# A change to a kernel

A Trainium2 kernel in raw Bass. Each change is traced through the code before it is run; then its result is given, and at the end why.

## The inputs

The reference program's inputs, by name, type and shape:

~~~text
x: float32 [8, 256, 256]
ctx_1024: float32 [8, 77, 256]
L0_attn_W_qkv: float32 [256, 768]
L0_attn_W_proj: float32 [256, 256]
L0_attn_b_proj: float32 [256]
L0_xattn_wq: float32 [256, 256]
L0_xattn_bq: float32 [256]
L0_xattn_wk: float32 [256, 256]
L0_xattn_bk: float32 [256]
L0_xattn_wv: float32 [256, 256]
L0_xattn_bv: float32 [256]
L0_xattn_wo: float32 [256, 256]
L0_xattn_bo: float32 [256]
L0_ffn_Wg: float32 [8, 256]
L0_ffn_W1: float32 [8, 682, 256]
L0_ffn_W2: float32 [8, 682, 256]
L0_ffn_W3: float32 [8, 256, 682]
L1_attn_ln_gamma: float32 [256]
L1_attn_ln_beta: float32 [256]
L1_attn_Wq: float32 [256, 1024]
L1_attn_Wk: float32 [256, 1024]
L1_attn_Wv: float32 [256, 1024]
L1_attn_Wo: float32 [1024, 256]
L1_xattn_Wv: float32 [16, 16]
L1_xattn_Wk: float32 [16, 16]
L1_xattn_Wq: float32 [16, 16]
L1_xattn_Wo: float32 [256, 256]
L1_xattn_bo: float32 [256]
L1_ffn_Wr: float32 [8, 256]
L1_ffn_W1: float32 [8, 1024, 256]
L1_ffn_b1: float32 [8, 1024]
L1_ffn_W2: float32 [8, 256, 1024]
L1_ffn_b2: float32 [8, 256]
~~~

## The kernel

This version passes the check below. Parts that the changes do not touch are left out, as marked.

~~~python
from contextlib import ExitStack
import concourse.bass as bass
from concourse import mybir
P = 128
ALU = mybir.AluOpType
ACT = mybir.ActivationFunctionType
AX = mybir.AxisListType
F32 = mybir.dt.float32
BF16 = mybir.dt.bfloat16
I32 = mybir.dt.int32
U32 = mybir.dt.uint32
B, S, D = 8, 256, 256
SC = 77
HEADS = 16
QT_N = S // P
DT = D // P
TILES = B * QT_N
# ... lines 18 to 21 left out
HALF_WINDOW = 64
MASKED = -1.0e30
EXPERTS = 8
TOP = 2
# ... lines 26 to 31 stand in the diff
              wq=None, wk=None, wv=None, wo=None, bq=None, bk=None, bv=None, bo=None,
              ctx_dram=None, x_landed=(), w_landed=(), route=None,
              other_loads=None, pending=None):
    X, ident, identb, neg_half, eps = env["X"], env["ident"], env["identb"], env["neg_half"], env["eps"]
# ... lines 36 to 47 left out
    NG = HEADS // HG
    UG = HG // G
    GP = dv // dh
    NT = NG // GP
    NF_OUT = NT + 1
# ... lines 53 to 69 left out
    NF, NK = len(fev), len(kev)
# ... lines 71 to 85 left out
    with ExitStack() as stack:
        def sb(n, shape, dt=F32):
            return stack.enter_context(nc.sbuf_tensor(f"{name}_{n}", shape, dt))
        used = []
        def sem(n):
            used.append(nc.alloc_semaphore(f"{name}_{n}"))
            return used[-1]
# ... lines 93 to 95 left out
        RING = 1 if route else 2
# ... lines 97 to 120 left out
        stats_done, var_done, rstd_done, xn_done = sem("stats"), sem("var"), sem("rstd"), sem("xn")
        ctx_landed = [sem("ctx0"), sem("ctx1")] if cross else None
        front_done, front_free = sem("front_done"), sem("front_free")
        keys_done, keys_free = sem("keys_done"), sem("keys_free")
        scores_done, max_done = sem("scores"), sem("max")
        exp_done, rtot_done, norm_done = sem("exp"), sem("rtot"), sem("norm")
        turned, turned_free = sem("turned"), [sem("turned_free0"), sem("turned_free1")]
        out_done, out_free = sem("out_done"), sem("out_free")
        init_done = sem("init")
        INITS = (2 if dh == 16 else 0) + (NB if windowed else 0)
        NO = NG + 1
        bias_done, veps_done, carried = sem("bias"), sem("veps"), sem("carried")
# ... lines 133 to 139 stand in the diff
            counts = sb("counts", [P, 2, QT_N, EXPERTS])
            place, picked = sb("place", [P, QT_N, EXPERTS]), sb("picked", [P, TOP, QT_N, EXPERTS])
            slot_f, slot_i = sb("slot_f", [P, TOP, QT_N]), sb("slot_i", [P, 2, QT_N, TOP], I32)
            apart, odds, first_gate = sb("apart", [P, QT_N]), sb("odds", [P, QT_N]), sb("first_gate", [P, QT_N])
            r_carrier = sb("r_carrier", [P, 1])
            r_carried, r_copied = sem("r_carried"), sem("r_copied")
            r_cell = sb("r_cell", [P, 1])
            r_init = sem("r_init")
            r_link = sem("r_link")
            r_var_done, r_veps_done, r_rstd_done, r_xn_done = (sem(n) for n in ("r_var", "r_veps", "r_rstd", "r_xn"))
            r_filled, r_emptied = sem("r_filled"), sem("r_emptied")
            both_done, apart_done, odds_done = sem("both"), sem("apart"), sem("odds")
            slot_done, scattered = sem("slot"), [sem("scattered0"), sem("scattered1")]
            LINKS = 15
# ... lines 154 to 162 left out
        def run(step, front, tail, eng):
            front(-1, 0)
            for i in range(NU - LOOK, NU):
                step("first", -1, 1, i)
            def batch(kind, b, par):
                for i in range(NU):
                    if kind != "last":
                        front(b, 1 - par, i)
                    step(kind, b, par, i)
            batch("start", 0, 0)
            with eng.Fori(0, B // 2 - 1) as pair:
                for par in (1, 0):
                    batch("mid", pair * 2 + 2 - par, par)
            batch("last", B - 1, 1)
            tail(B - 1, 1)
        with nc.Block() as block:
# ... lines 179 to 194 left out
            def _(eng):
                if not cross:
                    if other_loads:
                        other_loads(eng)
                    return
                def load(b, par, i):
                    if i is not None and i != 0:
                        return
                    if i is not None:
                        eng.wait_ge(front_done, count(NF, b - 1, f_at[("ct", 0)]))
                    eng.dma_start(ctx_in[0:SC, par, :], ctx_dram[bass.ds(b + 1, 1)].rearrange("a s d -> (a s) d")
                                  ).then_inc(ctx_landed[par], 16)
# ... lines 207 to 213 stand in the diff
                    for s, n in ((r_link, LINKS), (r_var_done, 1), (r_xn_done, 1), (r_copied, 3), (both_done, 1), (apart_done, 1), (slot_done, 1)):
                        eng.sem_inc(s, n)
                for s, n in ((stats_done, QT_N), (var_done, 1), (xn_done, QT_N), (keys_free, NK),
                             (max_done, NU), (rtot_done, NU),
                             (turned_free[1], NU // 2)):
                    eng.sem_inc(s, n)
                eng.sem_inc(out_free, 1)
# ... lines 221 to 323 left out
                def route_step(b, par, i):
# ... lines 325 to 327 left out
                    def linked(ins):
                        ins.then_inc(r_link, 1)
                        eng.wait_ge(r_link, count(LINKS, b, links[0]))
                        links[0] += 1
                    def carry(j):
                        eng.wait_ge(r_copied, count(3, b, j - 1))
                        eng.tensor_copy(r_carrier[:, :], eps[:, 0:1]).then_inc(r_copied, 1)
                    if i == 1:
                        eng.wait_ge(out_free, count(NF_OUT, b, NT))
# ... lines 337 to 343 left out
                        ins.then_inc(r_var_done, 1)
                    elif i == 2:
# ... lines 346 to 352 stand in the diff
                        eng.wait_ge(r_emptied, count(3, b, 1))
                        carry(2)
                        for q in range(QT_N):
                            ins = eng.max(top[:, q, :], logits[:, q, :])
                        linked(ins)
                        eng.tensor_tensor(apart[:, :], top[:, :, 1], top[:, :, 0], ALU.subtract).then_inc(apart_done, 1)
# ... lines 359 to 364 stand in the diff
                                                    index_f[:, :, k].unsqueeze(2).to_broadcast([P, QT_N, EXPERTS]), ALU.is_equal)
                        linked(ins)
                        eng.tensor_tensor(both[:, :, :], chosen[:, 0, :, :], chosen[:, 1, :, :], ALU.add).then_inc(both_done, 1)
# ... lines 368 to 374 stand in the diff
                        linked(eng.tensor_tensor(gate[:, :, 1], first_gate[:, :], odds[:, :], ALU.mult))
                        assert links[0] == 8
                    elif i == 7:
                        taken = route["taken"]
                        eng.wait_ge(r_emptied, count(3, b, 2))
                        for q in range(QT_N):
                            linked(eng.tensor_tensor(place[:, q, :], counts[:, 0, q, :], taken[:, :], ALU.add))
                            linked(eng.tensor_tensor(taken[:, :], counts[:, 1, q, :], taken[:, :], ALU.add))
                        linked(eng.tensor_tensor(picked[:, :, :, :], chosen[:, :, :, :],
# ... lines 384 to 390 stand in the diff
                        eng.sem_inc(slot_done, 1)
                def totals(nb, j):
# ... lines 393 to 395 left out
                def add_projection(b):
# ... lines 397 to 400 left out
                    eng.tensor_tensor(xb, xb, ps_o[:, :].rearrange("p (q d) -> p q d", q=QT_N), ALU.add
                                      ).then_inc(out_free, 1)
                def tail(b, par):
                    add_projection(b)
                    for i in range(NU):
                        route_step(b, par, i)
                    if route:
                        route["list_blocks"](eng)
# ... lines 409 to 508 left out
                def tail(b, par):
                    group_out(b, NG - 1)
                    for i in range(NU):
                        route_step(b, i)
# ... lines 513 to 584 left out
                def tail(b, par):
                    if route:
                        for i in range(NU):
                            route_step(b, par, i)
                        for j in range(QT_N * TOP):
                            send(b, par, j)
                        eng.wait_ge(scattered[0], B // 2 * 64 + 16)
                        eng.wait_ge(scattered[1], (B // 2 + 1) * 64)
                run(step, front, tail, eng)
            @block.tensor
            def _(eng):
# ... lines 596 to 760 left out
                def tail(b, par):
                    values(b, par, NG - 1)
                    projection(b)
                    for i in range(NU):
                        route_step(b, par, i)
                def projection(b):
                    eng.wait_ge(out_free, count(NF_OUT, b, NT - 1))
                    for q in range(QT_N):
                        for g in range(NT):
                            ins = eng.matmul(ps_o[:, q * D:(q + 1) * D], o_t[:, g, q * P:(q + 1) * P], wo[:, g, :],
                                             start=(g == 0), stop=(g == NT - 1))
                    ins.then_inc(out_done, 1)
# ... lines 773 to 779 stand in the diff
    PAIRS = HEADS // 2
    RING = 6
# ... lines 782 to 788 left out
    at = {ev: g for g, ev in enumerate(events)}
    on_scalar = [e[0] in "xq" for _, e in events]
    with ExitStack() as stack:
        def sb(n, shape, dt=F32):
            return stack.enter_context(nc.sbuf_tensor(f"{name}_{n}", shape, dt))
        used = []
        def sem(n):
            used.append(nc.alloc_semaphore(f"{name}_{n}"))
            return used[-1]
# ... lines 798 to 812 left out
        made = sem("made")
        taken_scalar, taken_vector = sem("taken_scalar"), sem("taken_vector")
        scores_done, max_done, exp_done = sem("scores"), sem("max"), sem("exp")
        rtot_done, norm_done, turned = sem("rtot"), sem("norm"), sem("turned")
        even_out, odd_out = sem("even_out"), sem("odd_out")
        values_done, o_out = sem("values"), sem("o_out")
        projected, added = sem("projected"), sem("added")
        def taken(eng, g):
# ... lines 821 to 826 left out
        steps = [(b, p) for b in range(B) for p in range(PAIRS)]
        def ahead(b, p, n):
# ... lines 829 to 840 stand in the diff
                        eng.wait_ge(stats_done, (b + 1) * QT_N)
                        for q in range(QT_N):
                            ins = eng.bn_aggr(mv[:, q, :], stats[:, q, :])
                        ins.then_inc(var_done, 1)
                    else:
                        eng.wait_ge(rstd_done, b + 1)
                        if b:
                            eng.wait_ge(made, at[b - 1, "x"] + 1)
# ... lines 849 to 851 left out
                def take(nb, e):
# ... lines 853 to 855 left out
                    eng.wait_ge(made, g + 1)
# ... lines 857 to 864 left out
                def maxima(b, p):
                    for k in range(2):
# ... lines 867 to 869 left out
                        eng.tensor_reduce(nmax[:, j % RING, :], src, AX.X, ALU.max, negate=True).then_inc(max_done, 1)
# ... lines 871 to 874 left out
                def add_projection(b):
                    eng.wait_ge(projected, b + 1)
# ... lines 877 to 884 stand in the diff
                        norm(b, part)
# ... lines 886 to 889 left out
                norm(1, 2)
# ... lines 891 to 897 stand in the diff
                        maxima(*ahead(b, p, 2))
# ... lines 899 to 901 left out
                    if b < B - 1:
                        for e in PLAN.get(p, []):
# ... lines 904 to 912 stand in the diff
            @block.scalar
            def _(eng):
                def take(nb, e):
# ... lines 916 to 918 left out
                    eng.wait_ge(made, g + 1)
# ... lines 920 to 962 left out
            def _(eng):
                def spread(b):
                    eng.wait_ge(var_done, b + 1)
                    eng.tensor_tensor(veps[:, :], mv[:, :, 1], eps[:, 0:QT_N], ALU.add).then_inc(veps_done, 1)
                    eng.wait_ge(veps_done, b + 1)
                    eng.tensor_tensor(rstd[:, :], veps[:, :], neg_half[:, 0:QT_N], ALU.pow).then_inc(rstd_done, 1)
                def normalise(b, p):
                    j = b * HEADS + 2 * p
                    eng.wait_ge(rtot_done, nth(b, p))
                    v = prob[:, j % RING:j % RING + 2, :, :].rearrange("p h q s -> p (h q) s")
# ... lines 973 to 988 stand in the diff
            def _(eng):
                for s, v in w_landed:
# ... lines 991 to 1087 left out
MAX_BLOCKS = TILES * TOP + EXPERTS
ROWS = TABLE_BLOCKS * P
LISTED = MAX_BLOCKS + 2
def expert_weights(nc, stack, name, columns, tiles, wa, wd, b1=None, b2=None):
    def sb(n, shape):
        return stack.enter_context(nc.sbuf_tensor(f"{name}_{n}", shape, F32))
    w = dict(up=[sb(f"w_up{i}", [P, DT, columns]) for i in range(2)],
             down=[sb(f"w_down{i}", [P, tiles, D]) for i in range(2)],
             b_up=[sb(f"b_up{i}", [P, tiles]) for i in range(2)] if b1 is not None else None,
             b_down=[sb(f"b_down{i}", [P, D]) for i in range(2)] if b1 is not None else None,
             landed=[nc.alloc_semaphore(f"{name}_weights{i}") for i in range(2)], loads=4 if b1 is not None else 2)
    def load(eng, e, par):
        landed = w["landed"][par]
        def one(d):
            return d[bass.ds(e, 1)].rearrange("a r c -> (a r) c")
        eng.dma_start(w["up"][par][:, :, :], one(wa).rearrange("(c p) h -> p c h", p=P)).then_inc(landed, 16)
        eng.dma_start(w["down"][par][:, :, :], one(wd).rearrange("(k p) d -> p k d", p=P)).then_inc(landed, 16)
        if b1 is not None:
            eng.dma_start(w["b_up"][par][:, :], one(b1)).then_inc(landed, 16)
# ... lines 1107 to 1132 stand in the diff
    blocks_i = tb("blocks_i", [P, EXPERTS], I32)
    base_i = tb("base_i", [P, EXPERTS + 1], I32)
    list_i = tb("list_i", [P, LISTED], I32)
# ... lines 1136 to 1140 left out
    link_v = nc.alloc_semaphore(f"{name}_link_v")
    def compute(eng):
        n = [0]
        def linked(ins):
            n[0] += 1
            ins.then_inc(link_v, 1)
            eng.wait_ge(link_v, n[0])
        linked(eng.tensor_tensor(tokens[:, :], route["taken"][:, :], env["regions"][:, :], ALU.subtract))
# ... lines 1149 to 1154 left out
        linked(eng.tensor_tensor_scan(cum_f[:, 1:EXPERTS + 1], env["ones"][:, 0:EXPERTS], blocks_f[:, :], 0.0,
                                      ALU.mult, ALU.add))
# ... lines 1157 to 1159 left out
        linked(eng.tensor_tensor(past[:, :, :], env["numbers"][:, 0:LISTED].unsqueeze(2).to_broadcast(shape),
                                 cum_f[:, 1:EXPERTS].unsqueeze(1).to_broadcast(shape), ALU.is_ge))
# ... lines 1162 to 1164 left out
        eng.tensor_tensor(list_i[:, :], list_f[:, :], env["numbers"][:, 0:LISTED], ALU.add)
    route["list_blocks"] = compute
    return dict(blocks=blocks_i, base=base_i, list=list_i, sems=[link_v])
# ... lines 1168 to 1173 left out
def moe(nc, name, env, gated, weights, listed, route=None):
# ... lines 1175 to 1177 left out
    used = list(listed["sems"])
    def sem(n):
        used.append(nc.alloc_semaphore(f"{name}_{n}"))
        return used[-1]
# ... lines 1182 to 1187 left out
    with ExitStack() as inner:
        def tb(n, shape, dt=F32):
            return inner.enter_context(nc.sbuf_tensor(f"{name}_{n}", shape, dt))
        table = route["table"]
        blocks_i, base_i, list_i = listed["blocks"], listed["base"], listed["list"]
        rows_landed, y_stored = sem("rows_landed"), sem("y_stored")
        ps_h = inner.enter_context(nc.psum_tensor(f"{name}_ps_h", [P, CHUNKS, 512], F32))
        ps_y = inner.enter_context(nc.psum_tensor(f"{name}_ps_y", [P, 512], F32))
# ... lines 1196 to 1202 stand in the diff
        y = tb("y", [P, D])
        rows_turned, rows_ready = sem("rows_turned"), sem("rows_ready")
        up_done, mid_done, hid_done = sem("up"), sem("mid"), sem("hid")
        down_done, y_done = sem("down"), sem("y")
        cleared, through = sem("cleared"), sem("through")
        def experts_loop(eng, body, after=None):
            def experts(pair):
                for par in range(2):
                    e = pair * 2 + par
                    count_e = eng.value_load(blocks_i[0:1, bass.ds(e, 1)], min_val=1, max_val=TILES)
                    base_e = eng.value_load(base_i[0:1, bass.ds(e, 1)], min_val=0, max_val=MAX_BLOCKS)
# ... lines 1214 to 1220 stand in the diff
            with eng.Fori(0, last if after else last + 1) as pair:
                experts(pair)
            if after:
                experts(last)
# ... lines 1225 to 1249 stand in the diff
                    eng.sem_inc(s, n)
                def turn_rows(n):
                    eng.wait_ge(rows_landed, (n + 1) * 16)
# ... lines 1253 to 1263 left out
                def down(n, par, c):
                    eng.wait_ge(hid_done, count(CHUNKS, n, c))
                    if c == 0:
                        eng.wait_ge(y_done, count(1, n - 1, 0))
# ... lines 1268 to 1270 left out
                    if c == CHUNKS - 1:
                        ins.then_inc(down_done, 1)
# ... lines 1273 to 1279 stand in the diff
                        up(n, par, c)
                    turn_rows(n + 1)
                    for c in range(CHUNKS):
                        down(n, par, c)
                experts_loop(eng, body)
            @block.scalar
            def _(eng):
                eng.preload_act_table(ACT.Silu if gated else ACT.Gelu)
                eng.sem_inc(rows_ready, 1)
                eng.sem_inc(mid_done if gated else hid_done, CHUNKS)
                def rows_out(n):
                    eng.wait_ge(rows_turned, count(1, n, 0))
# ... lines 1292 to 1298 stand in the diff
                            eng.wait_ge(hid_done, count(CHUNKS, n - 1, c))
                            if c < 2:
                                ins = eng.activation(mid[:, c, :], ps_h[:, c, 0:2 * P], ACT.Silu)
                            else:
                                eng.activation(mid[:, c, 0:P], ps_h[:, c, 0:P], ACT.Silu)
                                ins = eng.activation(mid[0:GATED_TAIL, c, P:2 * P],
                                                     ps_h[TAIL_AT:TAIL_AT + GATED_TAIL, c, P:2 * P], ACT.Silu)
                            ins.then_inc(mid_done, 1)
                    else:
                        eng.wait_ge(weights_landed[par], (pair + 1) * (16 * n_w))
                        eng.wait_ge(down_done, count(1, n - 1, 0))
                        for c in range(CHUNKS):
                            eng.wait_ge(up_done, count(CHUNKS, n, c))
                            for k in range(2):
                                ins = eng.activation(hid[:, c, k * P:(k + 1) * P], ps_h[:, c, k * P:(k + 1) * P], ACT.Gelu,
                                                     bias=b_up[par][:, 2 * c + k:2 * c + k + 1])
                            ins.then_inc(hid_done, 1)
                    rows_out(n + 1)
                experts_loop(eng, body)
            @block.vector
            def _(eng):
                if gated:
                    eng.sem_inc(hid_done, CHUNKS)
# ... lines 1322 to 1327 stand in the diff
                        ins = eng.tensor_tensor(hid[:, c, :], mid[:, c, :], ps_h[:, c, 2 * P:4 * P], ALU.mult)
                    else:
                        eng.tensor_tensor(hid[:, c, 0:P], mid[:, c, 0:P], ps_h[:, c, 2 * P:3 * P], ALU.mult)
# ... lines 1331 to 1349 stand in the diff
OUT_NAME = "out_0_dram"
def decoder(nc, a):
    with ExitStack() as stack:
        def sb(n, shape, dt=F32):
            return stack.enter_context(nc.sbuf_tensor(n, shape, dt))
        def sem(n):
            return nc.alloc_semaphore(n)
        X = sb("X", [P, TILES, D])
# ... lines 1358 to 1360 left out
        neg_half, eps = sb("neg_half", [P, QT_N]), sb("eps", [P, QT_N])
        env = dict(X=X, ident=ident, identb=identb, hmask16=hmask16, hmask64=hmask64, wmask=wmask, neg_half=neg_half, eps=eps)
# ... lines 1363 to 1371 stand in the diff
        wo1, bo1, bv1 = sb("wo1", [P, DT, D]), sb("bo1", [P, D]), sb("bv1", [P, D])
        bq1, bq1s, bk1 = sb("bq1", [P, DT]), sb("bq1s", [P, DT]), sb("bk1", [P, DT])
        wr0, wr1 = sb("wr0", [P, DT, EXPERTS]), sb("wr1", [P, DT, EXPERTS])
        wq3, wk3, wv3 = sb("wq3", [P, DT, D]), sb("wk3", [P, DT, D]), sb("wv3", [P, DT, D])
        wo3, bo3 = sb("wo3", [P, DT, D]), sb("bo3", [P, D])
        wq2, wk2, wv2, wo2 = sb("wq2", [P, DT, 1024]), sb("wk2", [P, DT, 1024]), sb("wv2", [P, DT, 1024]), sb("wo2", [P, 8, D])
        w2_landed = sem("w2_landed")
        gamma, beta = sb("gamma", [P, DT]), sb("beta", [P, DT])
# ... lines 1380 to 1389 stand in the diff
            @block.vector
            def _(eng):
                for m in (wq3, wk3, wv3):
                    eng.memset(m[:, :, :], 0.0).then_inc(cleared, 1)
                eng.memset(zero[:, :, :], 0.0).then_inc(cleared, 1)
            @block.gpsimd
            def _(eng):
                n = [0]
                def linked(ins):
                    n[0] += 1
                    ins.then_inc(consts, 1)
                    eng.wait_ge(consts, n[0])
# ... lines 1402 to 1405 left out
                for m, w in ((hmask16, 16), (hmask64, 64)):
                    linked(eng.memset(m[:, :], 1.0))
                    linked(eng.affine_select(out=m[:, :], in_=m[:, :], compare_op=ALU.is_ge, fill=0.0, base=0,
                                             pattern=[[-w, P // w]], channel_multiplier=1))
                    linked(eng.affine_select(out=m[:, :], in_=m[:, :], compare_op=ALU.is_ge, fill=0.0, base=w - 1,
                                             pattern=[[w, P // w]], channel_multiplier=-1))
                linked(eng.memset(wmask[:, :, :], 0.0))
                for q in range(QT_N):
                    apart = q * (P - HALF_WINDOW)
                    m = wmask[:, q, :]
                    for sign in (1, -1):
                        linked(eng.affine_select(out=m, in_=m, compare_op=ALU.is_ge, fill=MASKED,
                                                 base=HALF_WINDOW - sign * apart, pattern=[[sign, S - HALF_WINDOW]],
                                                 channel_multiplier=-sign))
                linked(eng.memset(neg_half[:, :], -0.5))
                linked(eng.memset(eps[:, :], LN_EPS))
                linked(eng.memset(ones[:, :], 1.0))
                linked(eng.affine_select(out=before[:, :], in_=ones[:, :], compare_op=ALU.is_gt, fill=0.0,
# ... lines 1424 to 1429 stand in the diff
            @block.scalar
            def _(eng):
                for dst, w in ((wq0, "wq0"), (wk0, "wk0"), (wv0, "wv0"), (wo0, "wo0")):
                    eng.dma_start(dst[:, :, :], tiled(a[w])).then_inc(w0_landed, 16)
                eng.dma_start(bo0[:, :], a["bo0"].unsqueeze(0).to_broadcast([P, D])).then_inc(w0_landed, 16)
            @block.sync
            def _(eng):
                eng.dma_start(X[:, 0:QT_N, :], x_v[:, 0:QT_N, :]).then_inc(x_first, 16)
                eng.dma_start(X[:, QT_N:TILES, :], x_v[:, QT_N:TILES, :]).then_inc(x_rest, 16)
        def later_loads(eng):
            def column(dst, v, s):
                eng.dma_start(dst[:, :], v.rearrange("(t p) -> p t", p=P), allow_slow_non_contiguous=True).then_inc(s, 16)
            def row(dst, v, s):
                eng.dma_start(dst[:, :], v.unsqueeze(0).to_broadcast([P, D])).then_inc(s, 16)
# ... lines 1444 to 1447 left out
            row(bv1, a["bv1"], w1_landed)
            row(bo1, a["bo1"], w1_landed)
# ... lines 1450 to 1456 stand in the diff
            column(gamma, a["gamma"], ln_landed)
            column(beta, a["beta"], ln_landed)
            for dst, w in ((wq3, "wq3"), (wk3, "wk3"), (wv3, "wv3")):
                for h in range(HEADS):
                    r = h % 8 * 16
                    eng.dma_start(dst[r:r + 16, h // 8, h * 16:(h + 1) * 16], a[w]).then_inc(w3_landed, 16)
# ... lines 1463 to 1470 stand in the diff
            @block.scalar
            def _(eng):
                eng.wait_ge(w1_landed, W1)
                eng.activation(bq1s[:, :], bq1[:, :], ACT.Copy, scale=16 ** -0.5).then_inc(bias_scaled, 1)
                eng.wait_ge(bias_scaled, 1)
# ... lines 1476 to 1480 left out
        with ExitStack() as inner:
            weights = expert_weights(nc, inner, "L0f", GATED_COLUMNS, GATED_TILES, a["w12_0"], a["w3_0"])
            listed = block_list(nc, inner, "L0r", env, routes[0])
            attention(nc, "L0x", env, dh=16, cross=True, q_scale=16 ** -0.5, wq=wq1, wk=wk1, wv=wv1, wo=wo1, bq=bq1s,
# ... lines 1485 to 1496 stand in the diff
            attention(nc, "L1x", env, dh=16, cross=True, q_scale=D ** -0.5, wq=wq3, wk=wk3, wv=wv3, wo=wo3, bo=bo3,
# ... lines 1498 to 1520 stand in the diff
    from concourse.bass_utils import run_bass_kernel_spmd
    i = {k: np.asarray(v) for k, v in inputs.items()}
# ... lines 1523 to 1525 left out
    for at, tail_at, w in ((0, TAIL_AT, i["L0_ffn_W1"]), (full, 0, i["L0_ffn_W2"])):
# ... lines 1527 to 1554 left out
~~~

## The check

Each version is built for the chip and then run in the instruction-level simulator with its race detector on. The run must end, and the outputs must be finite and agree with the reference within bounds. A version can fail by a data race, a semaphore race, a deadlock, NaN or inf, wrong values, a read of memory that it has not written, or a refusal by the build. The simulator fills memory that was never written with NaN and refuses most reads of bytes that still belong to an earlier tile. The race detector takes semaphore waits and drains, with what follows from them, as order. Queue order serves between TensorE's matmuls and transposes, except in the row-tile case below; on another engine it does not order a compute instruction's write after an earlier compute instruction's read, whatever the distance. It also counts as data races, when nothing orders them, two engines on one PSUM bank and 32-partition quadrant, reads included; two matmuls from different row tiles of one tiling mode into one bank and quadrant; and two Pool instructions in which different Q7 cores both read or both write the same 16 partitions, the cores being counted from each operand's start partition. A wait on an engine's compute instruction covers its earlier compute instructions. Most reads of SBUF or PSUM bytes last written under another tensor's name are refused, padding included.

## Change 1, to the kernel above

~~~diff
--- before.py
+++ after.py
@@ -26,6 +26,8 @@
 REGION = TILES
 SPARES = QT_N * TOP + 1
 TABLE_BLOCKS = EXPERTS * REGION + SPARES
+TOKENS = B * S
+TOKEN, GATE, FIRST_EXPERT, ROW = D, D + 1, D + 3, D + 4
 def count(per_batch, b, j):
     return (b + 1) * per_batch + j + 1
 def attention(nc, name, env, dh, windowed=False, cross=False, affine=None, q_scale=1.0,
@@ -133,7 +135,7 @@
         if route:
             r_stats, r_mv = sb("r_stats", [P, QT_N, 6]), sb("r_mv", [P, QT_N, 2])
             r_veps, r_rstd = sb("r_veps", [P, QT_N]), sb("r_rstd", [P, QT_N])
-            xr, xr_t = sb("xr", [P, 2, QT_N, D]), sb("xr_t", [P, DT, S])
+            xr, xr_t = sb("xr", [P, 2, QT_N, ROW]), sb("xr_t", [P, DT, S])
             logits, top = sb("logits", [P, QT_N, EXPERTS]), sb("top", [P, QT_N, 8])
             index, index_f = sb("index", [P, QT_N, 8], U32), sb("index_f", [P, QT_N, TOP])
             chosen, both = sb("chosen", [P, TOP, QT_N, EXPERTS]), sb("both", [P, QT_N, EXPERTS])
@@ -207,7 +209,16 @@
                 def step(kind, b, par, i):
                     if kind == "start" and i == 1 and other_loads:
                         other_loads(eng)
-                run(step, lambda b, par, i=None: load(b, par, i), lambda b, par: None, eng)
+                    if route and kind in ("mid", "last") and i == 2:
+                        keep(b - 1)
+                def keep(b):
+                    eng.wait_ge(out_free, count(NF_OUT, b, NT))
+                    eng.dma_start(route["sums"].rearrange("(t p) d -> p t d", p=P)[:, bass.ds(b * QT_N, QT_N), :],
+                                  X[:, bass.ds(b * QT_N, QT_N), :]).then_inc(route["kept"], 16)
+                def tail(b, par):
+                    if route:
+                        keep(b)
+                run(step, lambda b, par, i=None: load(b, par, i), tail, eng)
             @block.vector
             def _(eng):
                 if route:
@@ -346,7 +357,7 @@
                         eng.wait_ge(r_rstd_done, count(1, b, 0))
                         eng.wait_ge(scattered[par], 32 * (b - par) + (64 if par else 16))
                         for q in range(QT_N):
-                            ins = eng.tensor_scalar(xr[:, par, q, :], X[:, bass.ds(b * QT_N + q, 1), :].rearrange("p a d -> p (a d)"),
+                            ins = eng.tensor_scalar(xr[:, par, q, 0:D], X[:, bass.ds(b * QT_N + q, 1), :].rearrange("p a d -> p (a d)"),
                                                     r_mv[:, q, 0:1], r_rstd[:, q:q + 1], ALU.subtract, ALU.mult)
                         ins.then_inc(r_xn_done, 1)
                     elif i == 5:
@@ -359,6 +370,8 @@
                         for q in range(QT_N):
                             ins = eng.max_index(index[:, q, :], top[:, q, :], logits[:, q, :])
                         linked(ins)
+                        eng.tensor_copy(xr[:, par, :, FIRST_EXPERT], index[:, :, 0])
+                        eng.tensor_copy(xr[:, par, :, TOKEN], route["from_end"][:, bass.ds(b * QT_N, QT_N)])
                         linked(eng.tensor_copy(index_f[:, :, :], index[:, :, 0:TOP]))
                         for k in range(TOP):
                             ins = eng.tensor_tensor(chosen[:, k, :, :], route["experts"][:, :].unsqueeze(1).to_broadcast([P, QT_N, EXPERTS]),
@@ -368,7 +381,7 @@
                         assert links[0] == 5
                     elif i == 6:
                         eng.wait_ge(odds_done, count(1, b, 0))
-                        gate = route["gate"][:, bass.ds(b * QT_N, QT_N), :]
+                        gate = xr[:, par, :, GATE:GATE + TOP]
                         linked(eng.tensor_scalar(first_gate[:, :], odds[:, :], 1.0, None, ALU.add))
                         linked(eng.reciprocal(first_gate[:, :], first_gate[:, :]))
                         eng.tensor_copy(gate[:, :, 0], first_gate[:, :])
@@ -384,7 +397,6 @@
                                                  place[:, :, :].unsqueeze(1).to_broadcast([P, TOP, QT_N, EXPERTS]), ALU.mult))
                         linked(eng.tensor_reduce(slot_f[:, :, :], picked[:, :, :, :], AX.X, ALU.add))
                         by_token = slot_f[:, :, :].rearrange("p k t -> p t k")
-                        eng.tensor_copy(route["slot"][:, bass.ds(b * QT_N, QT_N), :], by_token)
                         eng.wait_ge(scattered[par], 32 * (b - par) + (64 if par else 16))
                         linked(eng.tensor_copy(slot_i[:, par, :, :], by_token))
                         assert links[0] == LINKS
@@ -773,7 +785,7 @@
                 run(step, front, tail, eng)
         nc.clear_and_free_semaphores(used)
         nc.all_engine_barrier()
-def attention_wide(nc, name, env, wq, wk, wv, wo, affine, q_scale, w_landed, pending):
+def attention_wide(nc, name, env, wq, wk, wv, wo, affine, q_scale, w_landed, x_dram, x_back):
     X, ident, neg_half, eps = env["X"], env["ident"], env["neg_half"], env["eps"]
     gamma, beta = affine
     DH = 64
@@ -829,12 +841,16 @@
             i = b * PAIRS + p + n
             return steps[i] if i < len(steps) else None
         with nc.Block() as block:
+            @block.sync
+            def _(eng):
+                for b in range(B):
+                    eng.dma_start(X[:, b * QT_N:(b + 1) * QT_N, :], x_dram[:, b * QT_N:(b + 1) * QT_N, :]).then_inc(x_back[b], 16)
             @block.vector
             def _(eng):
                 def norm(b, part):
                     tiles = range(b * QT_N, (b + 1) * QT_N)
                     if part == 0:
-                        eng.wait_ge(pending["added"], (b + 1) * QT_N)
+                        eng.wait_ge(x_back[b], 16)
                         for q, t in enumerate(tiles):
                             eng.bn_stats(stats[:, q, :], X[:, t, :]).then_inc(stats_done, 1)
                     elif part == 1:
@@ -877,8 +893,6 @@
                     xb = X[:, b * QT_N:(b + 1) * QT_N, :]
                     eng.tensor_tensor(xb, xb, ps_o[:, :].rearrange("p (q d) -> p q d", q=QT_N), ALU.add).then_inc(added, 1)
                 for b in range(2):
-                    for t in range(b * QT_N, (b + 1) * QT_N):
-                        pending["add"](eng, t)
                     for part in range(3):
                         if part == 2 and b == 1:
                             break
@@ -891,7 +905,7 @@
                 for e in FIRST_REST:
                     take(0, e)
                 totals(0, 0)
-                for i, (b, p) in enumerate(steps):
+                for b, p in steps:
                     if ahead(b, p, 1):
                         totals(*ahead(b, p, 1))
                     if ahead(b, p, 2):
@@ -904,9 +918,6 @@
                             take(b + 1, e)
                     if p == PROJECT_AT and b:
                         add_projection(b - 1)
-                    t = 2 * QT_N + i - 1
-                    if 2 * QT_N <= t < TILES:
-                        pending["add"](eng, t)
                     if b + 2 < B and p in (4, 5, 6):
                         norm(b + 2, p - 4)
                 add_projection(B - 1)
@@ -973,16 +984,11 @@
                     r = rtot[:, j % RING:j % RING + 2, :].rearrange("p h q -> p (h q)")
                     eng.tensor_tensor(v, v, r.unsqueeze(2).to_broadcast([P, 2 * QT_N, S]), ALU.mult).then_inc(norm_done, 1)
                 for b in range(2):
-                    for t in range(b * QT_N, (b + 1) * QT_N):
-                        pending["gather"](eng, t)
-                for b in range(2):
                     spread(b)
                 normalise(0, 0)
-                for i, (b, p) in enumerate(steps):
+                for b, p in steps:
                     if ahead(b, p, 1):
                         normalise(*ahead(b, p, 1))
-                    if 2 * QT_N + i < TILES:
-                        pending["gather"](eng, 2 * QT_N + i)
                     if b + 2 < B and p == 5:
                         spread(b + 2)
             @block.tensor
@@ -1107,26 +1113,6 @@
             eng.dma_start(w["b_down"][par][:, :], b2[bass.ds(e, 1), :].to_broadcast([P, D])).then_inc(landed, 16)
     w["load"] = load
     return w
-def combination(nc, stack, name, X, route):
-    gate, slot, table = route["gate"], route["slot"], route["table"]
-    ring = 2 * QT_N
-    got = stack.enter_context(nc.sbuf_tensor(f"{name}_got", [P, ring, TOP, D], F32))
-    gathered = [nc.alloc_semaphore(f"{name}_gathered{i}") for i in range(ring)]
-    first_added, added = nc.alloc_semaphore(f"{name}_first_added"), nc.alloc_semaphore(f"{name}_added")
-    def gather(eng, t):
-        if t >= ring:
-            eng.wait_ge(added, t - ring + 1)
-        for k in range(TOP):
-            eng.indirect_dma_start(got[:, t % ring, k, :], None, table,
-                                   bass.IndirectOffsetOnAxis(ap=slot[:, t, k:k + 1], axis=0)).then_inc(gathered[t % ring], 16)
-    def add(eng, t):
-        eng.wait_ge(gathered[t % ring], (t // ring + 1) * 16 * TOP)
-        for k, s in enumerate((first_added, added)):
-            eng.scalar_tensor_tensor(out=X[:, t, :], in0=got[:, t % ring, k, :], scalar=gate[:, t, k:k + 1],
-                                     in1=X[:, t, :], op0=ALU.mult, op1=ALU.add).then_inc(s, 1)
-            if k == 0:
-                eng.wait_ge(first_added, t + 1)
-    return dict(gather=gather, add=add, added=added, sems=[*gathered, first_added, added])
 def block_list(nc, stack, name, env, route):
     def tb(n, shape, dt=F32):
         return stack.enter_context(nc.sbuf_tensor(f"{name}_{n}", shape, dt))
@@ -1196,7 +1182,13 @@
         ps_x = inner.enter_context(nc.psum_tensor(f"{name}_ps_x", [P, 512], F32))
         w_up, w_down, b_up, b_down = (weights[k] for k in ("up", "down", "b_up", "b_down"))
         weights_landed = weights["landed"]
-        rows = tb("rows", [P, D])
+        rows = tb("rows", [P, ROW])
+        about = tb("about", [P, ROW - D])
+        from_end, token = tb("from_end", [P, 1]), tb("token", [P, 1], I32)
+        parts, gate = tb("parts", [P, TOP]), tb("gate", [P, 1])
+        plain_y = None if gated else tb("plain_y", [P, D])
+        turn, carried = tb("turn", [P, 1]), sem("carried")
+        about_taken, linked_v = sem("about_taken"), sem("linked_v")
         rows_t = tb("rows_t", [P, DT, P])
         mid = tb("mid", [P, CHUNKS, 2 * P]) if gated else None
         hid = tb("hid", [P, CHUNKS, 2 * P])
@@ -1214,7 +1206,7 @@
                     with eng.Fori(0, count_e) as i:
                         n = nc.s_assert_within(base_e + i, 0, MAX_BLOCKS - 1, skip_runtime_bounds_check_because=
                                                "the experts' block counts sum to MAX_BLOCKS at most")
-                        body(n, par, pair, e * REGION + i)
+                        body(n, par, pair, e * REGION + i, e)
                     if after and pair is not last:
                         after(e, par)
             last = EXPERTS // 2 - 1
@@ -1225,25 +1217,38 @@
         with nc.Block() as block:
             @block.sync
             def _(eng):
-                eng.sem_inc(y_stored, 16)
                 def load(n):
                     at = eng.value_load(list_i[0:1, bass.ds(n, 1)], min_val=0, max_val=TABLE_BLOCKS - 1)
                     eng.dma_start(rows[:, :], table[bass.ds(at * P, P), :]).then_inc(rows_landed, 16)
                 load(0)
                 eng.wait_ge(rows_turned, count(1, 0, 0))
+                eng.wait_ge(about_taken, count(1, 0, 0))
                 load(1)
-                def body(n, par, pair, place):
+                def body(n, par, pair, place, e):
                     eng.wait_ge(rows_turned, count(1, n + 1, 0))
+                    eng.wait_ge(about_taken, count(1, n + 1, 0))
                     load(n + 2)
-                    eng.wait_ge(y_done, count(1, n, 0))
-                    at = nc.s_assert_within(place, 0, TABLE_BLOCKS - SPARES - 1, skip_runtime_bounds_check_because=
-                                            "an expert has REGION blocks at most")
-                    eng.dma_start(table[bass.ds(at * P, P), :], y[:, :]).then_inc(y_stored, 16)
                 experts_loop(eng, body, after=lambda e, par: weights["load"](eng, e + 2, par))
                 last = eng.value_load(base_i[0:1, EXPERTS:EXPERTS + 1], min_val=EXPERTS, max_val=MAX_BLOCKS)
-                eng.wait_ge(y_stored, (last + 1) * 16)
                 eng.wait_ge(rows_landed, (last + 2) * 16)
                 eng.sem_inc(through, 1)
+            @block.gpsimd
+            def _(eng):
+                eng.dma_start(table[(TABLE_BLOCKS - 1) * P:TABLE_BLOCKS * P, :], route["zero"][:, 0, :]).then_inc(y_stored, 16)
+                eng.wait_ge(route["kept"], 16 * B)
+                eng.memset(turn[:, :], 0.0).then_inc(carried, 1)
+                def carry(n):
+                    eng.wait_ge(carried, n + 1)
+                    eng.tensor_tensor(turn[:, :], env["eps"][:, 0:1], env["eps"][:, 0:1], ALU.add).then_inc(carried, 1)
+                def body(n, par, pair, place, e):
+                    eng.wait_ge(y_done, count(1, n, 0))
+                    carry(n)
+                    eng.indirect_dma_start(route["sums"], bass.IndirectOffsetOnAxis(ap=token[:, 0:1], axis=0), y[:, :], None,
+                                           bounds_check=TOKENS - 1, oob_is_err=False, compute_op=ALU.add).then_inc(y_stored, 16)
+                experts_loop(eng, body)
+                last = eng.value_load(base_i[0:1, EXPERTS:EXPERTS + 1], min_val=EXPERTS, max_val=MAX_BLOCKS)
+                eng.wait_ge(y_stored, (last + 1) * 16)
+                carry(last)
             @block.tensor
             def _(eng):
                 for s, n in ((rows_turned, 1), (up_done, CHUNKS), (down_done, 1)):
@@ -1273,7 +1278,7 @@
                 turn_rows(0)
                 if gated:
                     eng.wait_ge(cleared, 1)
-                def body(n, par, pair, place):
+                def body(n, par, pair, place, e):
                     eng.wait_ge(weights_landed[par], (pair + 1) * (16 * n_w))
                     eng.wait_ge(rows_ready, count(1, n, 0))
                     for c in range(CHUNKS):
@@ -1292,7 +1297,7 @@
                     eng.activation(rows_t[:, :, :], ps_x[:, 0:D].rearrange("p (c s) -> p c s", c=DT),
                                    ACT.Copy).then_inc(rows_ready, 1)
                 rows_out(0)
-                def body(n, par, pair, place):
+                def body(n, par, pair, place, e):
                     if gated:
                         for c in range(CHUNKS):
                             eng.wait_ge(up_done, count(CHUNKS, n, c))
@@ -1322,6 +1327,29 @@
                     eng.memset(hid[:, CHUNKS - 1, P:2 * P], 0.0).then_inc(cleared, 1)
                     eng.wait_ge(cleared, 1)
                 eng.sem_inc(y_done, 1)
+                eng.sem_inc(about_taken, 1)
+                LINKS = 2 if gated else 3
+                def linked(ins, n, k):
+                    ins.then_inc(linked_v, 1)
+                    eng.wait_ge(linked_v, n * LINKS + k + 1)
+                def take_about(n):
+                    eng.wait_ge(rows_landed, (n + 1) * 16)
+                    eng.tensor_copy(about[:, :], rows[:, D:ROW]).then_inc(about_taken, 1)
+                def token_and_gate(n, place, e):
+                    eng.wait_ge(about_taken, count(1, n, 0))
+                    eng.wait_ge(y_stored, (n + 1) * 16)
+                    at = nc.s_assert_within(place, 0, TABLE_BLOCKS - SPARES - 1, skip_runtime_bounds_check_because=
+                                            "an expert has REGION blocks at most")
+                    expert = route["experts"][:, bass.ds(e, 1)]
+                    eng.tensor_scalar(from_end[:, :], env["row_numbers"][:, bass.ds(at, 1)], route["taken"][:, bass.ds(e, 1)],
+                                      about[:, TOKEN - D:TOKEN - D + 1], ALU.is_lt, ALU.mult)
+                    for k, op in enumerate((ALU.is_equal, ALU.not_equal)):
+                        ins = eng.tensor_scalar(parts[:, k:k + 1], about[:, FIRST_EXPERT - D:FIRST_EXPERT - D + 1], expert,
+                                                about[:, GATE - D + k:GATE - D + k + 1], op, ALU.mult)
+                    linked(ins, n, 0)
+                    eng.tensor_scalar(token[:, :], from_end[:, :], -1.0, float(TOKENS), ALU.mult, ALU.add)
+                    linked(eng.tensor_tensor(gate[:, :], parts[:, 0:1], parts[:, 1:2], ALU.add), n, 1)
+                take_about(0)
                 def gate_hidden(n, c):
                     eng.wait_ge(mid_done, count(CHUNKS, n, c))
                     if c < 2:
@@ -1331,19 +1359,21 @@
                         ins = eng.tensor_tensor(hid[0:GATED_TAIL, c, P:2 * P], mid[0:GATED_TAIL, c, P:2 * P],
                                                 ps_h[0:GATED_TAIL, c, P:2 * P], ALU.mult)
                     ins.then_inc(hid_done, 1)
-                def body(n, par, pair, place):
+                def body(n, par, pair, place, e):
                     if gated:
                         eng.wait_ge(down_done, count(1, n - 1, 0))
                         for c in range(CHUNKS):
                             gate_hidden(n, c)
                     else:
                         eng.wait_ge(weights_landed[par], (pair + 1) * (16 * n_w))
+                    token_and_gate(n, place, e)
+                    take_about(n + 1)
                     eng.wait_ge(down_done, count(1, n, 0))
-                    eng.wait_ge(y_stored, (n + 1) * 16)
-                    if gated:
-                        eng.tensor_copy(y[:, :], ps_y[:, 0:D]).then_inc(y_done, 1)
-                    else:
-                        eng.tensor_tensor(y[:, :], ps_y[:, 0:D], b_down[par][:, :], ALU.add).then_inc(y_done, 1)
+                    made = ps_y[:, 0:D]
+                    if not gated:
+                        linked(eng.tensor_tensor(plain_y[:, :], made, b_down[par][:, :], ALU.add), n, 2)
+                        made = plain_y[:, :]
+                    eng.tensor_scalar(y[:, :], made, gate[:, 0:1], None, ALU.mult).then_inc(y_done, 1)
                 experts_loop(eng, body)
     nc.clear_and_free_semaphores(used)
     nc.all_engine_barrier()
@@ -1363,9 +1393,10 @@
         before, ones = sb("before", [P, P]), sb("ones", [P, P])
         numbers, regions = sb("numbers", [P, LISTED]), sb("regions", [P, EXPERTS])
         env.update(ones=ones, numbers=numbers, regions=regions)
-        zero = sb("zero", [P, 1, D])
+        zero = sb("zero", [P, 1, ROW])
+        row_numbers, from_end = sb("row_numbers", [P, TABLE_BLOCKS]), sb("from_end", [P, TILES])
+        env.update(row_numbers=row_numbers)
         taken = [sb(f"taken{i}", [P, EXPERTS]) for i in range(2)]
-        gate, slot = sb("gate", [P, TILES, TOP]), sb("slot", [P, TILES, TOP], I32)
         wq0, wk0, wv0 = sb("wq0", [P, DT, D]), sb("wk0", [P, DT, D]), sb("wv0", [P, DT, D])
         wo0, bo0 = sb("wo0", [P, DT, D]), sb("bo0", [P, D])
         wq1, wk1, wv1 = sb("wq1", [P, DT, D]), sb("wk1", [P, DT, D]), sb("wv1", [P, DT, D])
@@ -1380,10 +1411,11 @@
         consts, cleared, x_first, x_rest = sem("consts"), sem("cleared"), sem("x_first"), sem("x_rest")
         w0_landed, w1_landed, w3_landed = sem("w0_landed"), sem("w1_landed"), sem("w3_landed")
         wr_landed, ln_landed = sem("wr_landed"), sem("ln_landed")
-        bias_scaled, zeroed, stored = sem("bias_scaled"), sem("zeroed"), sem("stored")
-        table = nc.dram_tensor("expert_table", [ROWS, D], F32, kind="Internal").ap()
+        bias_scaled, zeroed = sem("bias_scaled"), sem("zeroed")
+        kept, x_back = [sem(f"kept{i}") for i in range(2)], [sem(f"x_back{b}") for b in range(B)]
+        table = nc.dram_tensor("expert_table", [ROWS, ROW], F32, kind="Internal").ap()
+        sums0 = nc.dram_tensor("sums0", [TOKENS, D], F32, kind="Internal").ap()
         x_v = a["x"].rearrange("b (q p) d -> p (b q) d", p=P)
-        out_v = a["out"].rearrange("b (q p) d -> p (b q) d", p=P)
         def tiled(w):
             return w.rearrange("(t p) n -> p t n", p=P)
         with nc.Block() as block:
@@ -1424,6 +1456,10 @@
                                          base=0, pattern=[[1, P]], channel_multiplier=-1))
                 linked(eng.iota(numbers[:, :], pattern=[[1, LISTED]], base=0, channel_multiplier=0,
                                 allow_small_or_imprecise_dtypes=True))
+                linked(eng.iota(row_numbers[:, :], pattern=[[P, TABLE_BLOCKS]], base=0, channel_multiplier=1,
+                                allow_small_or_imprecise_dtypes=True))
+                linked(eng.iota(from_end[:, :], pattern=[[-P, TILES]], base=TOKENS, channel_multiplier=-1,
+                                allow_small_or_imprecise_dtypes=True))
                 for m in (regions, *taken):
                     linked(eng.iota(m[:, :], pattern=[[REGION * P, EXPERTS]], base=0, channel_multiplier=0,
                                     allow_small_or_imprecise_dtypes=True))
@@ -1450,7 +1486,7 @@
             for dst, w in ((wq2, "wq2"), (wk2, "wk2"), (wv2, "wv2"), (wo2, "wo2")):
                 eng.dma_start(dst[:, :, :], tiled(a[w])).then_inc(w2_landed, 16)
             eng.wait_ge(cleared, 4)
-            eng.dma_start(table[0:ROWS - SPARES * P, :].rearrange("(k p) d -> p k d", p=P), zero[:, :, :].to_broadcast([P, ROWS // P - SPARES, D])
+            eng.dma_start(table[0:ROWS - SPARES * P, :].rearrange("(k p) d -> p k d", p=P), zero[:, :, :].to_broadcast([P, ROWS // P - SPARES, ROW])
                           ).then_inc(zeroed, 16)
             for dst, w in ((wr0, "wr0"), (wr1, "wr1")):
                 eng.dma_start(dst[:, :, :], tiled(a[w])).then_inc(wr_landed, 16)
@@ -1463,8 +1499,9 @@
             eng.dma_start(wo3[:, :, :], tiled(a["wo3"])).then_inc(w3_landed, 16)
             row(bo3, a["bo3"], w3_landed)
         W0, W1, W3 = 5 * 16, 8 * 16, (3 * HEADS + 2) * 16
-        routes = [dict(wr=wr, taken=t, experts=numbers[:, 0:EXPERTS], before=before, ones=ones, gate=gate, slot=slot,
-                       table=table, zero=zero, zeroed=((zeroed, 16),)) for wr, t in ((wr0, taken[0]), (wr1, taken[1]))]
+        routes = [dict(wr=wr, taken=t, experts=numbers[:, 0:EXPERTS], before=before, ones=ones, from_end=from_end,
+                       table=table, zero=zero, zeroed=((zeroed, 16),), sums=sums, kept=k)
+                  for wr, t, sums, k in ((wr0, taken[0], sums0, kept[0]), (wr1, taken[1], a["out"].rearrange("b s d -> (b s) d"), kept[1]))]
         attention(nc, "L0a", env, dh=16, windowed=True, q_scale=16 ** -0.5, wq=wq0, wk=wk0, wv=wv0, wo=wo0, bo=bo0,
                   x_landed=((x_first, 16), (x_rest, 16)), w_landed=((w0_landed, W0),), other_loads=later_loads)
         with nc.Block() as block:
@@ -1485,12 +1522,8 @@
                       bk=bk1, bv=bv1, bo=bo1, ctx_dram=a["ctx"], w_landed=((w1_landed, W1), (wr_landed, 32)),
                       route=routes[0], other_loads=first_experts(weights))
             moe(nc, "L0f", env, True, weights, listed, route=routes[0])
-        with ExitStack() as inner:
-            pending = combination(nc, inner, "L0c", X, routes[0])
-            attention_wide(nc, "L1a", env, wq2, wk2, wv2, wo2, (gamma, beta), 1 / 8,
-                           ((w2_landed, 64), (ln_landed, 32)), pending)
-            nc.clear_and_free_semaphores(pending["sems"])
-            nc.all_engine_barrier()
+        attention_wide(nc, "L1a", env, wq2, wk2, wv2, wo2, (gamma, beta), 1 / 8, ((w2_landed, 64), (ln_landed, 32)),
+                       sums0.rearrange("(t p) d -> p t d", p=P), x_back)
         with ExitStack() as inner:
             weights = expert_weights(nc, inner, "L1f", PLAIN_TILES * P, PLAIN_TILES, a["w1_1"], a["w2_1"], a["b1_1"], a["b2_1"])
             listed = block_list(nc, inner, "L1r", env, routes[1])
@@ -1498,23 +1531,6 @@
                       ctx_dram=a["ctx"], w_landed=((w3_landed, W3),), route=routes[1],
                       other_loads=first_experts(weights))
             moe(nc, "L1f", env, False, weights, listed, route=routes[1])
-        with ExitStack() as inner:
-            last = combination(nc, inner, "L1c", X, routes[1])
-            with nc.Block() as block:
-                @block.gpsimd
-                def _(eng):
-                    for t in range(TILES):
-                        last["gather"](eng, t)
-                @block.vector
-                def _(eng):
-                    for t in range(TILES):
-                        last["add"](eng, t)
-                @block.sync
-                def _(eng):
-                    for t in range(TILES):
-                        eng.wait_ge(last["added"], t + 1)
-                        eng.dma_start(out_v[:, t, :], X[:, t, :]).then_inc(stored, 16)
-                    eng.wait_ge(stored, 16 * TILES)
 def kernel(**inputs):
     import numpy as np
     import concourse.bacc as bacc
~~~

### Trace

1. Hunks in order.
- Constants: `TOKENS`=2048, `TOKEN`=256, `GATE`=257, `FIRST_EXPERT`=259, `ROW`=260.
- `xr` widens to `ROW`.
- Sync block of `attention`: `keep(b)` copies `X` to `sums` after `out_free`, raises `kept`.
- Routing steps 2, 5, 6: Vector writes `xr` columns 0:256, then 259 and 256, then 257:259.
- Routing step 7: the copy into `route["slot"]` goes.
- `attention_wide`: Sync reloads `X` from `sums0` on `x_back[b]`; `pending` adds and gathers go.
- `combination` removed.
- `moe`: new `about`, `from_end`, `token`, `parts`, `gate`, `plain_y`, `turn`; semaphores `carried`, `about_taken`, `linked_v`; `body` gains `e`.
- `moe` Sync: the store of `y` goes, waits on `about_taken` come. New Pool block scatter-adds `y` into `sums`.
- `moe` Vector: `take_about`, `token_and_gate`, gated `y`.
- `decoder`: two iotas, wider `zero` and `table`, `sums0`, `kept`, `x_back`; final combination and store removed.

2. `keep`. `run` issues "mid" for b=1..6 and "last" for b=7, so `keep(0..6)` at i==2, and `tail` gives `keep(7)`. Eight DMAs bring `kept` to 128, equal to Pool's `wait_ge(route["kept"], 16 * B)`, the full count. The wait `count(NF_OUT, b, NT)` is the one routing step 1 uses for the finished projection add of batch b. Each route owns its `kept`, so no stale count remains.

3. New `xr` columns. Could they overwrite a slot still being scattered? Step 2 of the same batch waits `scattered[par]` on Vector before steps 5 and 6 write. Could a scatter read them early? The copies to columns 259 and 256 precede `linked(eng.tensor_copy(index_f...))`, the gate writes precede or are a linked instruction, and `sem_inc(slot_done, 1)` follows the last link. `send` is left out; it needs `slot_i`, written later still. `index` is read after `linked(ins)` on `max_index`. No link is added, so `links[0] == 5`, 8 and `LINKS` hold. All 260 columns are written before a send.

4. `rows` and `about`. `about_taken` starts at 1 and `take_about(n)` makes it n+2 = `count(1, n, 0)`. Sync waits 2 before `load(1)` and n+3 before `load(n + 2)`, so Vector's read of `rows` is over first. `take_about(n + 1)` overwrites `about`, read by three `tensor_scalar`s in `token_and_gate(n)`; `linked(ins, n, 0)` waits on the last of them. The reads themselves follow `wait_ge(about_taken, count(1, n, 0))`. No cycle: `take_about(n+1)` needs `load(n+1)`, which needs only `take_about(n)` and `turn_rows(n)`.

5. `linked_v`. Gated: waits 1, 2 at n=0, then 3, 4; plain: 1, 2, 3, then 4, 5, 6. These match the increments per body. `from_end` and `parts` are rewritten at n+1 after link 1 of body n covered their readers. `gate` (read by the `y` instruction of body n) is rewritten after `wait_ge(y_stored, (n + 2) * 16)`, which follows the scatter that waited `y_done`; `plain_y` is covered alike.

6. `y_stored`. The `sem_inc` is replaced by Pool's zero DMA: 16. Scatter n waits `y_done` n+2, which follows Vector's wait for (n+1)*16, so one DMA is in flight at a time and each wait has a single way to be met. The Trainium skill, "DMA: Bandwidth & Descriptors", says an accumulating DMA loses writes that land between its read and write; consecutive scatters are serialized by this chain, and the `keep` writes by `kept`. `token` and `y` are rewritten after the same wait. The final wait is (last+1)*16.

7. The zero DMA writes table block `TABLE_BLOCKS - 1`=132, a spare. Can Sync's `load` read it unordered? `load(0)` and `load(1)` have no `y_stored` wait behind them. `base_i[EXPERTS]` is at least 8, so entries 0 and 1 are real blocks; look-ahead loads `last` and `last+1` follow `about_taken` from bodies that waited `y_stored`. The list's arithmetic is left out. Earlier scatters into spares end before the barrier closing `attention`.

8. Indices. `row_numbers[p,k]` = 128k+p and `taken[e]` = 2048e + count, so `is_lt` marks live rows. `from_end[p,t]` = 2048 − 128t − p, hence `token` = 128t+p, the row of `"(t p) d -> p t d"`; this equals b·256+q·128+p for `out`. Dead rows give 2048, above `bounds_check`=2047, with `oob_is_err=False`, so they are dropped. The same page requires unique destination indices within one scatter; a token chooses two different experts, so live rows in a block are distinct, and only dropped rows repeat. All values are exact in fp32.

9. Dead rows' content. In layer 0 they are zeros from the widened fill (`zero` is memset over `[:, :, :]`). In layer 1 they hold finite layer-0 rows or still those zeros, masked by `taken1`. 0 times a finite number stays finite. The gate is column 257 if the first expert is e, else 258, as the old `gate[:, t, k]` assigned.

10. Operand legality. `tensor_scalar` takes two fp32 pointer scalars, the same dtype as the Trainium skill, "VectorE: DVE Perf Modes", requires. The gated `y` instruction has one PSUM input, after `down_done`. Pool touches only SBUF and DRAM, and accumulation is issued from Pool. The dynamic slices `ds(at, 1)` and `ds(e, 1)` on Vector stay within 133 and 8 columns. Whether the builder takes register-offset pointer scalars, the Trainium skill does not say.

11. Pool's `turn`. Memset makes `carried` 1; `carry(n)` waits n+1 and makes n+2; `carry(last)` waits last+1, reached after `last` bodies. Every write to `turn` follows the previous one, with all operands starting at partition 0.

12. Removed waits. `norm` part 0 now waits `x_back[b]` on Vector, one semaphore per DMA; later Vector accesses of batch b follow. The reload reads `sums0` after the barrier that ends `moe`, and Pool reaches it only after the last `y_stored` wait. It overwrites `X` after `keep` (via `kept`) and the barriers. The `stored` wait is replaced by that same Pool wait for `out`. Where `norm(b + 2, 0)` lost its adds, only the `x_back` wait is needed.

13. Space and counts. Growth per partition is about 0.7 KiB persistent plus 1 KiB for `plain_y`; `got` (8 KiB) goes. Ten semaphores are added at top level. The zero fill has 128×128/16 = 1024 descriptors per engine, far under 65,535.

14. No unordered pair, miscounted wait or unwritten read turned up in the printed lines. The riskiest new access is the accumulating scatter into `sums`, closed by `wait_ge(route["kept"], 16 * B)` and Vector's `wait_ge(y_stored, (n + 1) * 16)`. The remaining exposure is the builder's handling of dynamic operands and the unprinted `send` and list code. The forecast is a pass.

Verdict before the run: it passes the check (chance of passing: 66 in 100).

### Result

The version failed with a data race.

~~~text
RaceCondition: Single-core race (core 0)
WRITE(L0f_w_down0) without proper synchronization with prior op READ(L0f_w_down0) which is PE instruction #2369, but this WRITE is only synchronized with PE instructions through #2368. The current op is SDMA packets on HWDGE queue of SP (qSPDynamicHW) engines 0,1,2,3,4,5,6,7,8,9,10,11,12,13,14,15 (#98 on engine 0).
Prior Instruction I-6306 :  PE Matmult wait:S[L0f_y]>=R[PE_tmp_6298] out=[dt.float32@L0f_ps_y_set:[[512, 128], [1, 256]]] in=[dt.float32@L0f_w_down0_set:[[1536, 128], [1, 256]], dt.float32@L0f_hid_set:[[768, 128], [1, 128]]] start_tensor_calc=True stop_tensor_calc=False tile_size=(128, 128) tile_position=(0, 0) 
Current Instruction I-5888 :  SP DMACopy out=[dt.float32@L0f_w_down0_set:[[1536, 128], [256, 6], [1, 256]], R64[SP_bcreg0_lo:SP_bcreg0_hi]] in=[dt.float32@in_w3_0_dram_set:R[SP_tmp_5886][[256, 128], [32768, 6], [1, 256]], R64[SP_bcreg0_lo:SP_bcreg0_hi]] queue=qSPDynamicHW mode=Copy oob_is_err=True cce_op=AluOpType.bypass single_packet=False ant_dge_precooked=True  update:S[L0f_weights0]+=16
~~~

## Trying a fix

The message sets SP's DMA write of `L0f_w_down0` against PE matmul #2369, which reads that tensor; SP is ordered after PE only through #2368. The write is `weights["load"](eng, e + 2, par)`, called through `after`. In PE's body `turn_rows(n + 1)` comes before `down(n, par, c)`, so Sync's waits on `rows_turned` and `about_taken` leave the down matmuls of the expert's last block open. The change moved the store of `y` to Pool and took `eng.wait_ge(y_done, count(1, n, 0))` out of Sync's body with it. The repair has to order the reload after all readers of that parity's weights, Vector's `b_down` read in the plain layer included. `y_done` covers both; `down_done` would miss that read. Both layers share this body.

~~~diff
--- before.py
+++ after.py
@@ -1229,4 +1229,5 @@
                     eng.wait_ge(about_taken, count(1, n + 1, 0))
                     load(n + 2)
+                    eng.wait_ge(y_done, count(1, n, 0))
                 experts_loop(eng, body, after=lambda e, par: weights["load"](eng, e + 2, par))
                 last = eng.value_load(base_i[0:1, EXPERTS:EXPERTS + 1], min_val=EXPERTS, max_val=MAX_BLOCKS)
~~~

The `y` instruction of block n waits `down_done`, so `count(1, n, 0)` puts the down matmuls, and the bias reads, before the reload. The wait stands after `load(n + 2)`, and block n needs only `load(n + 1)`, issued one body earlier, so no cycle arises. The next `y_done` increment follows the counted one through `y_stored`. No count or space changes. The remaining risk is a second fault in later blocks or the plain layer, which this stop hid; a pass is likelier. Chance of passing: 80 in 100.

The patched version passed the check.

The pass confirms that the restored `y_done` wait orders the refill after its readers; the patched version was not run on a chip. It cures the fault. It closes no overlap of the row loads: `load(n + 3)` already waits for `take_about(n + 2)`, which follows block n's `y` on Vector. Only an expert's last block needs the wait. The bias reads were not tested alone.

## Why change 1 failed

The rule comes from the message: a DMA's write must be synchronized after an engine's earlier read of the same bytes. Before the change, Sync's wait for storing `y` also protected the weight slot that `after` refills.

A chip can be harmed, depending on timing (not run). The Trainium skill, "DMA: Bandwidth & Descriptors", states that DMA engines wait on no semaphore, so expert e+2's weights can land during expert e's projection.

The trace in hindsight. Step 1 recorded the hunk as "the store of `y` goes, waits on `about_taken` come" and left out the deleted `wait_ge(y_done, count(1, n, 0))`. Step 12, "Removed waits", covered `x_back` and `stored` but not this one. No step visited `after(e, par)`, the Sync instruction group that follows the loop body, or asked what else the wait covered.

Step 14's "No unordered pair" does not hold. In the ungated layer `b_up` and `b_down` lose the same cover, which the patched version restores; no run showed them alone. `w_up` stays covered through `rows_turned`.

Step 13's 0.7 KiB does not hold: by the printed shapes, the persistent additions are 612 bytes (0.6 KiB), before the 256 bytes of `gate` and `slot` are taken off.

To carry over. When a change deletes a wait, as it may when it moves a DMA to another queue, list every later instruction on that queue, loop-exit callbacks such as a weight reload included, and whatever is ordered through them. For each buffer those instructions overwrite, find a remaining order, direct or through a chain, that reaches its last readers.
